# A change to a kernel

A Trainium2 kernel in raw Bass. Each change is traced through the code before it is run; then its result is given, and at the end why.

## The inputs

The reference program's inputs, by name, type and shape:

~~~text
L0_attn_hidden_states: float32 [4, 512, 256]
L0_attn_w_qkv: float32 [768, 256]
L0_attn_w_o: float32 [256, 256]
L0_ffn_router_w: float32 [256, 16]
L0_ffn_W1: float32 [16, 256, 512]
L0_ffn_W2: float32 [16, 512, 256]
~~~

## The kernel

This version passes the check below. Parts that the changes do not touch are left out, as marked.

~~~python
from contextlib import ExitStack
import concourse.bass as bass
from concourse import mybir
P = 128
B, S, H = 4, 512, 256
NH, HD = 16, 16
T = B * S
TT = T // P
QT = S // P
KC = H // P
E, F = 16, 512
FC = F // P
TOPK = 2
MOE_TILES = (TOPK * T + E * (P - 1)) // P
SLOT_TILES = T // P + 1
EPS = 1e-5
NEG = -1.0e30
HALF = 8
TURNS = B * NH // HALF
PAIRS = HALF // 2
UNITS = 5
TU = PAIRS * UNITS
ROWS = 4 * HD
VW = 2 * HD + 1
POOL_LOW = (2,)
LAG = 3
PRING = 5
SRING = 4
F32 = mybir.dt.float32
BF16 = mybir.dt.bfloat16
I32 = mybir.dt.int32
U32 = mybir.dt.uint32
ALU = mybir.AluOpType
ACT = mybir.ActivationFunctionType
X = mybir.AxisListType.X
SECOND = [[(0, 0, 0, 0)], [(0, 1, 128, 0), (0, 3, 384, 384)], [(0, 2, 256, 0), (1, 2, 256, 256)],
          [(1, 0, 0, 0)], [(1, 1, 128, 0), (1, 3, 384, 384)]]
FIRST = [[(0, 3, 0)], [(0, 2, 0), (0, 0, 384)], [(0, 1, 0), (1, 1, 256)], [(1, 3, 0)], [(1, 2, 0), (1, 0, 384)]]
W_SLOTS = 3
def post_norm_moe_layer(nc, x, xT, wqkvT, woT, router, W1, W2, out):
    ctx = ExitStack()
    with ctx:
        def sb(name, shape, dt):
            return ctx.enter_context(nc.sbuf_tensor(name, shape, dt))
        def sem(name):
            return ctx.enter_context(nc.semaphore(name))
        q_scr = nc.dram_tensor("q_scr", [TURNS, HALF, ROWS, S], BF16, kind="Internal").ap()
        k_scr = nc.dram_tensor("k_scr", [TURNS, HALF, ROWS, S], BF16, kind="Internal").ap()
        x1_scr = nc.dram_tensor("x1_scr", [T, 2 * H], BF16, kind="Internal").ap()
        slot_scr = nc.dram_tensor("slot_scr", [E * SLOT_TILES * P, 1], I32, kind="Internal").ap()
        y_scr = nc.dram_tensor("y_scr", [MOE_TILES * P, H], F32, kind="Internal").ap()
        w1 = sb("w1", [P, E, KC * 2 * F], BF16)
        w2 = sb("w2", [P, E, FC * 2 * H], BF16)
        ax = sb("ax", [P, T // P * H], F32)
        hold_v = sb("hold_v", [P, TURNS * QT * HALF * VW * 2 // 4], F32)
        hold_q = sb("hold_q", [P, 2048], F32)
        hold_w = sb("hold_w", [P, 3 * KC * F], F32)
        wqkv = sb("wqkv", [P, 2, KC, 3 * H], BF16)
        wo = sb("wo", [P, 2, KC, H], BF16)
        rout = sb("rout", [P, KC, E], F32)
        ident = sb("ident", [P, P], F32)
        identb = sb("identb", [P, P], BF16)
        maskb = sb("maskb", [P, 2 * P], BF16)
        before = sb("before", [P, P], BF16)
        onesb = sb("onesb", [P, P], BF16)
        pvs = sb("pvs", [P, 2, 2 * QT, VW], F32)
        onum = sb("onum", [P, 2 * QT, HD], F32)
        orec = sb("orec", [P, 2 * QT], F32)
        m8 = sb("m8", [P, 2, 2 * QT], F32)
# ... lines 70 to 95 left out
        hf = hw[:, 0:2048].bitcast(F32).rearrange("p (r n) -> p r n", r=2)
        hhi = hw[:, 0:2048].rearrange("p (r n two) -> p r n two", r=2, two=2)[:, :, :, 1]
        hlo = hw[:, 2048:3072].rearrange("p (r n) -> p r n", r=2)
        yg = hold_v[:, 0:4096].rearrange("p (r i k n) -> p r i k n", r=2, i=QT, k=2)
        fin = hold_w[:, 0:2048].rearrange("p (r i n) -> p r i n", r=2, i=QT)
        st = sb("st", [P, QT, 6], F32)
        mv = sb("mv", [P, QT, 2], F32)
        ve = sb("ve", [P, QT], F32)
        rstd = sb("rstd", [P, QT], F32)
        mhalf = sb("mhalf", [P, QT], F32)
        lg = sb("lg", [P, QT, E], F32)
        top = sb("top", [P, QT, 8], F32)
        topi = sb("topi", [P, QT, 8], U32)
        topf = sb("topf", [P, QT, 2], F32)
        hot = sb("hot", [P, TT, TOPK, E], F32)
        anyb = sb("anyb", [P, QT, E], BF16)
        excl = sb("excl", [P, QT, E], BF16)
        total = sb("total", [P, E], BF16)
        pree = sb("pree", [P, QT, E], F32)
        prod = sb("prod", [P, TT, TOPK, E], F32)
        posf = sb("posf", [P, TT, TOPK], F32)
        posu = sb("posu", [P, TT, TOPK], U32)
        gate = sb("gate", [P, TT, TOPK], F32)
        gtmp = sb("gtmp", [P, 2, QT], F32)
        e_i = sb("e_i", [P, E], I32)
        e_f = sb("e_f", [P, E], F32)
        eoff = sb("eoff", [P, E], F32)
        e128 = sb("e128", [P, E], F32)
        j_i = sb("j_i", [P, MOE_TILES + 1], I32)
        j_f = sb("j_f", [P, MOE_TILES + 1], F32)
        tok = sb("tok", [P, TT], I32)
        pcol_i = sb("pcol_i", [P, 1], I32)
        pcol = sb("pcol", [P, 1], F32)
        zero_i = sb("zero_i", [P, E * SLOT_TILES], I32)
        ones_f = sb("ones_f", [P, E], F32)
        cnt = sb("cnt", [P, E], F32)
        nt = sb("nt", [P, E], F32)
        binc = sb("binc", [P, E], F32)
        base = sb("base", [P, E], F32)
        delta = sb("delta", [P, E], F32)
        big = sb("big", [P, (MOE_TILES + 1) * E], F32)
        ef = sb("ef", [P, MOE_TILES + 1], F32)
        ei = sb("ei", [P, MOE_TILES + 1], I32)
        lep = sb("lep", [P, E], F32)
        used = sb("used", [P, E], F32)
        colf = sb("colf", [P, 4], F32)
        rowu = sb("rowu", [P, 1], U32)
        slots = sb("slots", [P, P], I32)
        slotf = sb("slotf", [P, P], F32)
        gidx = sb("gidx", [P, MOE_TILES + 1], U32)
        idx1 = sb("idx1", [P, 2], U32)
        idx2 = sb("idx2", [P, 2], U32)
        ps = ctx.enter_context(nc.psum_tensor("ps", [P, 8, 512], F32))
        S1B, S2B, PVB, MB = 0, 2, 6, 7
        ld_w, ld_r, ld_x1 = [sem("ld_w0"), sem("ld_w1")], sem("ld_r"), sem("ld_x1")
        ld_x = [sem(f"ld_xT{b}") for b in range(B)]
        cst = sem("cst")
        cst_v = sem("cst_v")
        zero_out = sem("zero_out")
        w_hi, w_lo, x_hi, x_lo = sem("w_hi"), sem("w_lo"), sem("x_hi"), sem("x_lo")
        qkv_rdy, qkv_hi, qkv_lo = sem("qkv_rdy"), sem("qkv_hi"), sem("qkv_lo")
        ev_out = [sem(f"ev_out{m}") for m in range(4)]
        stk_in = [sem(f"stk_in{k}") for k in range(PAIRS)]
        mrow_in = [sem(f"mrow_in{k}") for k in range(PAIRS)]
        s1_rdy, s1_max = sem("s1_rdy"), sem("s1_max")
        mT_rdy, m_hi, m_lo = sem("mT_rdy"), sem("m_hi"), sem("m_lo")
        s2_rdy, exp_done, sel_done, lo_done, pv_done = (sem("s2_rdy"), sem("exp_done"), sem("sel_done"),
                                                         sem("lo_done"), sem("pv_done"))
        lo_pool = sem("lo_pool")
        pv_cp, nrm_step, nrm_done = sem("pv_cp"), sem("nrm_step"), sem("nrm_done")
        wch_in = [sem(f"wch_in{n}") for n in range(W_SLOTS)]
        wch_hi, wch_lo = sem("wch_hi"), sem("wch_lo")
        aT_rdy, aT_hi, aT_lo, op_rdy, res_done, ln_step = (sem("aT_rdy"), sem("aT_hi"), sem("aT_lo"),
                                                           sem("op_rdy"), sem("res_done"), sem("ln_step"))
        var_rdy, rstd_rdy, x1_rdy, x1_hi, x1_lo, x1_out = (sem("var_rdy"), sem("rstd_rdy"), sem("x1_rdy"),
                                                           sem("x1_hi"), sem("x1_lo"), sem("x1_out"))
        x1T_rdy, x1T_cp, lg_rdy, rt = sem("x1T_rdy"), sem("x1T_cp"), sem("lg_rdy"), sem("rt")
        any_rdy, pre_rdy, pos_rdy, gexp_in, gexp, gate_done = (sem("any_rdy"), sem("pre_rdy"), sem("pos_rdy"),
                                                               sem("gexp_in"), sem("gexp"), sem("gate_done"))
        scat = sem("scat")
        cnt_rdy, plan, row_rdy, slot_in, slotT_in, slotT, gidx_rdy, ei_rdy = (
            sem("cnt_rdy"), sem("plan"), sem("row_rdy"), sem("slot_in"), sem("slotT_in"), sem("slotT"),
            sem("gidx_rdy"), sem("ei_rdy"))
        i_cp, go = sem("i_cp"), sem("go")
        xg_in = [sem("xg_in0"), sem("xg_in1")]
# ... lines 181 to 186 left out
        def w1_views(e, buf):
            return (W1[bass.ds(e, 1)].rearrange("e (c p) n -> p (e c) n", p=P),
                    wchunk[:, buf, :].rearrange("p (c n) -> p c n", n=F),
                    [w1[:, bass.ds(e, 1), :].rearrange("p e (c a n) -> p (e c) a n", a=2, n=F)[:, :, a, :] for a in (0, 1)])
        def w2_views(e, buf):
            return (W2[bass.ds(e, 1)].rearrange("e (c p) n -> p (e c) n", p=P),
                    wchunk[:, buf, :].rearrange("p (c n) -> p c n", n=H),
                    [w2[:, bass.ds(e, 1), :].rearrange("p e (c a n) -> p (e c) a n", a=2, n=H)[:, :, a, :] for a in (0, 1)])
        def matrix(turn, n):
            return w1_views(2 * turn + n, n) if n < 2 else w2_views(turn, n)
        A_CHUNKS = W_SLOTS * TURNS
        ALL_CHUNKS = 2 * E
# ... lines 199 to 201 left out
        def _(sp):
            def fetch(turn, n):
                src, stage, _ = matrix(turn, n)
                sp.dma_start(stage, src).then_inc(wch_in[n], 16)
# ... lines 206 to 214 left out
            sp.dma_start(slot_scr.rearrange("(p n) o -> p (n o)", p=P), zero_i[:, :]).then_inc(zero_out, 16)
            with sp.Fori(0, B) as b:
                for m in range(4):
                    scr = q_scr if m < 2 else k_scr
                    order = "u h (d e a) t -> a (u h d) e t" if m >= 2 else "u h (d a e) t -> a (u h d) e t"
                    dst = scr[bass.ds(2 * b + m % 2, 1)].rearrange(order, d=HD, a=2)
                    sp.wait_ge(qkv_lo, 6 * b + m + 1)
                    for part in range(2):
                        sp.dma_start(dst[part], ev[:, m, part, :].unsqueeze(1).to_broadcast([P, 2, S])).then_inc(ev_out[m], 16)
            def load_stack(u, k):
                sp.dma_start(qstk[0:ROWS, k, :, :],
                             q_scr[u, 2 * k:2 * k + 2].rearrange("h r t -> r h t")).then_inc(stk_in[k], 16)
                sp.dma_start(kstk[0:ROWS, k, :, :],
                             k_scr[u, 2 * k:2 * k + 2].rearrange("h r t -> r h t")).then_inc(stk_in[k], 16)
            def load_stack_dyn(u, k):
                for scr, stk in ((q_scr, qstk), (k_scr, kstk)):
                    sp.dma_start(stk[0:ROWS, k, :, :], scr[bass.ds(u, 1), 2 * k:2 * k + 2].rearrange(
                        "u h r t -> r (u h) t")).then_inc(stk_in[k], 16)
            def send_maxima(pair, k):
                sp.wait_ge(m_lo, pair + 1)
                for part in range(2):
                    sp.dma_start(qstk[ROWS + part:ROWS + part + 1, k, :, :].rearrange("o h (i q) -> o (h i) q", i=QT),
                                 mrow[:, k % 2, part, :]).then_inc(mrow_in[k], 16)
# ... lines 238 to 241 left out
            send_maxima(0, 0)
            def turn(u, last):
                for k in range(PAIRS):
                    pair = PAIRS * u + k
                    if not (last and k > 0):
                        if k > 0:
                            sp.wait_ge(s2_rdy, UNITS * pair)
                            load_stack_dyn(u + 1, k - 1)
                        else:
                            if not isinstance(u, int) or u > 0:
                                sp.wait_ge(s2_rdy, UNITS * pair)
                            load_stack_dyn(u, PAIRS - 1)
                    if not (last and k == PAIRS - 1):
                        send_maxima(pair + 1, (k + 1) % PAIRS)
                    if k > 0 and not last:
                        sp.wait_ge(wch_lo, W_SLOTS * u + k)
                        fetch(u + 1, k - 1)
            turn(0, False)
            with sp.Fori(1, TURNS - 1) as u:
                turn(u, False)
            turn(TURNS - 1, True)
            def late_fetch(n):
                if n < W_SLOTS:
                    sp.wait_ge(wch_lo, A_CHUNKS - W_SLOTS + n + 1)
                else:
                    sp.wait_ge(wch_lo, A_CHUNKS + n - W_SLOTS + 1)
                src, stage, _ = w2_views(E // 2 + n, n % W_SLOTS)
                sp.dma_start(stage, src).then_inc(wch_in[n % W_SLOTS], 16)
            def residual(b):
                if b > 0:
                    sp.wait_ge(res_done, 2 * b)
                sp.dma_start(xres, x[b * S:(b + 1) * S, :].rearrange("(i p) n -> p i n", p=P)).then_inc(ld_x1, 16)
# ... lines 274 to 278 left out
            for b in range(B):
                sp.wait_ge(x1_lo, b + 1)
                sp.dma_start(x1_scr[b * S:(b + 1) * S, :].rearrange("(i p) n -> p i n", p=P), x1hl).then_inc(x1_out, 16)
                if b + 1 < B:
                    residual(b + 1)
                for n in range(W_SLOTS + 2 * b, min(W_SLOTS + 2 * b + 2, E // 2)):
                    late_fetch(n)
            with sp.Fori(0, MOE_TILES // 2) as jj:
                for k in range(2):
                    sp.wait_ge(y_cp, 2 * jj + k + 1)
                    sp.dma_start(y_scr[bass.ds((2 * jj + k) * P, P), :], ysb[:, k, :]).then_inc(y_out[k], 16)
            sp.wait_ge(y_cp, MOE_TILES)
            sp.dma_start(y_scr[(MOE_TILES - 1) * P:, :], ysb[:, 0, :]).then_inc(y_out[0], 16)
            for b in range(B):
                sp.wait_ge(fin_rdy, b + 1)
# ... lines 294 to 298 left out
        def _(pool):
            n = [0]
            def made(ins):
                ins.then_inc(cst, 1)
                n[0] += 1
                pool.wait_ge(cst, n[0])
# ... lines 305 to 336 left out
            def split_low(views, c):
                _, stage, (high, low) = views
                pool.wait_ge(wch_hi, c + 1)
                pool.tensor_tensor(low, stage, high, ALU.subtract).then_inc(wch_lo, 1)
# ... lines 341 to 346 left out
            def late_low(n):
                split_low(w2_views(E // 2 + n, n % W_SLOTS), A_CHUNKS + n)
            def norm_factor(b):
                pool.wait_ge(var_rdy, b + 1)
                pool.tensor_tensor(rstd[:, :], ve[:, :], mhalf[:, :], ALU.pow).then_inc(rstd_rdy, 1)
            def place_tokens(b):
                pool.wait_ge(pos_rdy, b + 1)
                for i in range(QT):
                    for k in range(TOPK):
                        t = QT * b + i
                        pool.indirect_dma_start(slot_scr, bass.IndirectOffsetOnAxis(ap=posu[:, t, k:k + 1], axis=0),
                                                tok[:, t:t + 1], None).then_inc(scat, 16)
            pool.wait_ge(zero_out, 16)
            norm_factor(0)
# ... lines 361 to 368 left out
            pool.indirect_dma_start(slots[0:MOE_TILES + 1, :], None, slot_scr.rearrange("(r n) o -> r (n o)", n=P),
                                    bass.IndirectOffsetOnAxis(ap=rowu[0:MOE_TILES + 1, 0:1], axis=0)).then_inc(slot_in, 16)
            pool.wait_ge(gidx_rdy, 1)
            pool.wait_ge(x1_out, 16 * B)
            def gather(j, k, first):
                if not first:
                    pool.wait_ge(xgT_rdy, j - 1)
                    pool.wait_ge(xg_in[k], 16 * (j // 2) if isinstance(j, int) else 8 * (j - k))
                pool.tensor_copy(idx1[:, k:k + 1], gidx[:, bass.ds(j, 1)]).then_inc(i_cp, 1)
                pool.wait_ge(i_cp, j + 1)
                pool.sem_inc(go, 1)
                pool.indirect_dma_start(xg[:, k, :], None, x1_scr,
                                        bass.IndirectOffsetOnAxis(ap=idx1[:, k:k + 1], axis=0)).then_inc(xg_in[k], 16)
            for k in range(2):
                gather(k, k, True)
# ... lines 384 to 386 left out
            gather(MOE_TILES - 1, 0, False)
            pool.wait_ge(y_out[0], 16 * (MOE_TILES // 2 + 1))
            pool.wait_ge(y_out[1], 16 * (MOE_TILES // 2))
            for t in range(TT):
                if t == 2 * QT or t == 3 * QT:
                    pool.wait_ge(f_step, 6 * QT * (t // QT - 1))
                for k in range(TOPK):
                    pool.indirect_dma_start(yg[:, t // QT % 2, t % QT, k, :], None, y_scr,
                                            bass.IndirectOffsetOnAxis(ap=posu[:, t, k:k + 1], axis=0)).then_inc(yg_in[t // QT % 2], 16)
        @block.scalar
        def _(act):
# ... lines 398 to 416 left out
            def maxima_high(pair, k, wait_sent):
                act.wait_ge(mT_rdy, pair + 1)
                if wait_sent is not None:
                    act.wait_ge(mrow_in[(k - 2) % PAIRS], wait_sent)
                act.mul(mrow[:, k % 2, 0, :], ps[0:2 * QT, MB, 0:P], -1.0).then_inc(m_hi, 1)
            def pv_copy(pair, k):
                act.wait_ge(pv_done, UNITS * (pair + 1))
                if not (isinstance(pair, int) and pair < 2):
                    act.wait_ge(nrm_done, pair - 1)
                act.copy(pvs[:, k % 2, :, :], ps[:, PVB, 0:2 * QT * VW].rearrange("p (a c) -> p a c", c=VW)).then_inc(pv_cp, 1)
            maxima_high(0, 0, None)
            def turn(u, first, last):
                for k in range(PAIRS):
                    pair = PAIRS * u + k
# ... lines 431 to 452 left out
            def attention_high(b):
                for c in range(KC):
                    act.wait_ge(aT_rdy, KC * b + c + 1)
                    act.wait_ge(op_rdy, 2 * b)
                    act.copy(aT[:, 0, c, :], ps[:, c, :]).then_inc(aT_hi, 1)
            attention_high(0)
            for b in range(B):
# ... lines 460 to 470 left out
                for n in (2 * b, 2 * b + 1):
# ... lines 472 to 474 left out
                    act.copy(high, stage).then_inc(wch_hi, 1)
            def expert_tile(j, k, free):
                act.wait_ge(h_rdy, j + 1)
                if free:
                    act.wait_ge(y_rdy, j - 1)
                act.activation(hf[:, k, :], ps[:, 2 + k, :], ACT.Silu).then_inc(h_act, 1)
            def result(j, k, free):
                act.wait_ge(y_rdy, j + 1)
                if free:
                    act.wait_ge(y_out[k], 8 * (j - k))
                act.copy(ysb[:, k, :], ps[:, 4 + k, 0:H]).then_inc(y_cp, 1)
# ... lines 486 to 500 left out
        def _(dve):
# ... lines 502 to 514 left out
            dve.wait_ge(cst_v, 3)
            dve.tensor_scalar(eoff[:, :], e_f[:, :], float(SLOT_TILES * P), None, ALU.mult).then_inc(cst_v, 1)
            dve.tensor_scalar(e128[:, :], e_f[:, :], float(P), None, ALU.mult).then_inc(cst_v, 1)
            with dve.Fori(0, B) as b:
                for m in range(4):
                    dve.wait_ge(qkv_hi, 6 * b + m + 1)
                    dve.tensor_tensor(ev[:, m, 1, :], ps[:, m, :], ev[:, m, 0, :], ALU.subtract).then_inc(qkv_lo, 1)
                for v in range(2):
                    dve.wait_ge(qkv_hi, 6 * b + 4 + v + 1)
                    for i in range(2):
                        vs = vst[:, bass.ds(2 * b, 2), 2 * v + i, :, :]
                        ins = dve.tensor_tensor(vs[:, :, :, HD:2 * HD],
                                                ps[:, 4 + v, i * H:(i + 1) * H].rearrange("p (f h d) -> p f h d", f=2, d=HD),
                                                vs[:, :, :, 0:HD], ALU.subtract)
                    ins.then_inc(qkv_lo, 1)
            def unit_max(g, k, n, wait_m8):
                dve.wait_ge(s1_rdy, g + 1)
                if n == 0 and wait_m8 is not None:
                    dve.wait_ge(mT_rdy, wait_m8)
                bank = S1B + (UNITS * k + n) % 2
                m = m8[:, k % 2, :]
                if n == 2:
                    ins = dve.tensor_reduce(m.rearrange("p (h i) -> p h i", i=QT)[:, :, 1],
                                            ps[:, bank, :].rearrange("p (h n) -> p h n", h=2), X, ALU.max)
                else:
                    for h, i, c in FIRST[n]:
                        ins = dve.tensor_reduce(m[:, h * QT + i:h * QT + i + 1], ps[:, bank, c:c + (i + 1) * P], X, ALU.max)
                ins.then_inc(s1_max, 1)
            def maxima_low(pair, k):
                dve.wait_ge(m_hi, pair + 1)
                dve.scalar_tensor_tensor(mrow[:, k % 2, 1, :], ps[0:2 * QT, MB, 0:P], -1.0, mrow[:, k % 2, 0, :],
                                         ALU.mult, ALU.subtract).then_inc(m_lo, 1)
            def low_part(g, slot):
                dve.wait_ge(sel_done, g + 1)
                dve.tensor_tensor(plo[:, slot, :], pf[:, slot, :], phi[:, slot, :], ALU.subtract).then_inc(lo_done, 1)
            def normalise(pair, u, k):
                dve.wait_ge(pv_cp, pair + 1)
                if not (isinstance(pair, int) and pair == 0):
                    dve.wait_ge(nrm_done, pair)
                v = pvs[:, k % 2, :, :]
                dve.reciprocal(orec[:, :], v[:, :, 2 * HD]).then_inc(nrm_step, 1)
                dve.tensor_tensor(onum[:, :, :], v[:, :, 0:HD], v[:, :, HD:2 * HD], ALU.add).then_inc(nrm_step, 1)
                dve.wait_ge(nrm_step, 2 * pair + 2)
                dst = at[:, bass.ds(u, 1), :, 2 * k * HD:2 * (k + 1) * HD].rearrange("p u i (h d) -> p (u i) h d", d=HD)
                dve.tensor_tensor(dst, onum[:, :, :].rearrange("p (i h) d -> p i h d", h=2),
                                  orec[:, :].rearrange("p (i h) -> p i h", h=2).unsqueeze(3).to_broadcast([P, QT, 2, HD]),
                                  ALU.mult).then_inc(nrm_done, 1)
            for n in range(UNITS):
                unit_max(n, 0, n, None)
            maxima_low(0, 0)
            for n in range(UNITS):
                unit_max(UNITS + n, 1, n, None)
            def turn(u, first, last):
                for k in range(PAIRS):
                    pair = PAIRS * u + k
                    for n in range(UNITS):
                        g = TU * u + UNITS * k + n
                        if not (last and k >= 2):
                            unit_max(g + 2 * UNITS, (k + 2) % PAIRS, n, pair + 1)
                        if n == 2 and not (last and k == PAIRS - 1):
                            maxima_low(pair + 1, (k + 1) % PAIRS)
                        if n not in POOL_LOW:
                            low_part(g, (UNITS * k + n) % PRING)
                        if n == UNITS - 1 and not (first and k == 0):
                            normalise(pair - 1, u if k > 0 else u - 1, (k - 1) % PAIRS)
            turn(0, True, False)
            with dve.Fori(1, TURNS - 1) as u:
                turn(u, False, False)
            turn(TURNS - 1, False, True)
            normalise(PAIRS * TURNS - 1, TURNS - 1, PAIRS - 1)
            kr = [0]
            def chain(ins):
                kr[0] += 1
                ins.then_inc(rt, 1)
                dve.wait_ge(rt, kr[0])
            def attention_low(b):
                for c in range(KC):
                    dve.wait_ge(aT_hi, KC * b + c + 1)
                    dve.tensor_tensor(aT[:, 1, c, :], ps[:, c, :], aT[:, 0, c, :], ALU.subtract).then_inc(aT_lo, 1)
            def residual(b):
# ... lines 595 to 606 left out
                dve.wait_ge(ln_step, 2 * QT * (b + 1))
                dve.tensor_scalar(ve[:, :], mv[:, :, 1], EPS, None, ALU.add).then_inc(var_rdy, 1)
            attention_low(0)
            residual(0)
            for b in range(B):
# ... lines 612 to 640 left out
                    chain(dve.tensor_tensor(excl[:, i, :], excl[:, i - 1, :], anyb[:, i - 1, :], ALU.add))
                dve.tensor_tensor(total[:, :], excl[:, QT - 1, :], anyb[:, QT - 1, :], ALU.add).then_inc(any_rdy, 1)
                if b + 1 < B:
                    residual(b + 1)
                dve.wait_ge(gexp, b + 1)
                chain(dve.tensor_scalar(gtmp[:, 0, :], gtmp[:, 1, :], 1.0, None, ALU.add))
                chain(dve.reciprocal(gate[:, tiles, 0], gtmp[:, 0, :]))
                dve.tensor_tensor(gate[:, tiles, 1], gate[:, tiles, 0], gtmp[:, 1, :], ALU.mult).then_inc(gate_done, 1)
                dve.wait_ge(pre_rdy, b + 1)
                chain(dve.tensor_tensor(pree[:, :, :], ps[:, 7, 0:QT * E].rearrange("p (i e) -> p i e", e=E),
                                        eoff[:, :].unsqueeze(1).to_broadcast([P, QT, E]), ALU.add))
                for i in range(TOPK):
                    ins = dve.tensor_tensor(prod[:, 0:QT, i, :], hb[:, :, i, :], pree[:, :, :], ALU.mult)
                chain(ins)
                chain(dve.tensor_reduce(posf[:, tiles, :], prod[:, 0:QT, :, :], X, ALU.add))
                dve.tensor_copy(posu[:, tiles, :], posf[:, tiles, :]).then_inc(pos_rdy, 1)
            kk = [0]
            def step(ins):
                kk[0] += 1
                ins.then_inc(plan, 1)
                dve.wait_ge(plan, kk[0])
            J = MOE_TILES + 1
            dve.wait_ge(cnt_rdy, 1)
            step(dve.tensor_copy(cnt[:, :], ps[:, 6, 0:E]))
            cmp = big[:, 0:E * E].rearrange("p (e m) -> p e m", m=E)
            step(dve.tensor_tensor(cmp, cnt[:, :].unsqueeze(2).to_broadcast([P, E, E]),
                                   e128[:, :].unsqueeze(1).to_broadcast([P, E, E]), ALU.is_gt))
            step(dve.tensor_reduce(nt[:, :], cmp, X, ALU.add))
            step(dve.tensor_tensor_scan(binc[:, :], ones_f[:, :], nt[:, :], 0.0, ALU.mult, ALU.add))
            step(dve.tensor_scalar(lep[:, :], binc[:, :], pcol[:, 0:1], None, ALU.is_le))
            dve.tensor_reduce(colf[:, 0:1], lep[:, :], X, ALU.add).then_inc(plan, 1)
            kk[0] += 1
            step(dve.tensor_tensor(used[:, :], lep[:, :], nt[:, :], ALU.mult))
            step(dve.tensor_reduce(colf[:, 1:2], used[:, :], X, ALU.add))
            step(dve.tensor_scalar(colf[:, 2:3], colf[:, 0:1], float(E - 1), float(SLOT_TILES), ALU.min, ALU.mult))
            step(dve.tensor_tensor(colf[:, 3:4], pcol[:, :], colf[:, 1:2], ALU.subtract))
            step(dve.tensor_scalar(colf[:, 3:4], colf[:, 3:4], float(SLOT_TILES - 1), None, ALU.min))
            dve.tensor_tensor(rowu[:, :], colf[:, 2:3], colf[:, 3:4], ALU.add).then_inc(row_rdy, 1)
            le = big[:, :].rearrange("p (j e) -> p j e", e=E)
            step(dve.tensor_tensor(le, binc[:, :].unsqueeze(1).to_broadcast([P, J, E]),
                                   j_f[:, :].unsqueeze(2).to_broadcast([P, J, E]), ALU.is_le))
            step(dve.tensor_reduce(ef[:, :], le, X, ALU.add))
            dve.tensor_scalar(ei[:, :], ef[:, :], float(E - 1), None, ALU.min).then_inc(ei_rdy, 1)
            step(dve.tensor_tensor(base[:, :], binc[:, :], nt[:, :], ALU.subtract))
            step(dve.scalar_tensor_tensor(delta[:, :], base[:, :], float(P), eoff[:, :], ALU.mult, ALU.subtract))
            step(dve.tensor_tensor(prod[:, :, :, :].rearrange("p t k e -> p (t k) e"),
                                   hot[:, :, :, :].rearrange("p t k e -> p (t k) e"),
                                   delta[:, :].unsqueeze(1).to_broadcast([P, TT * TOPK, E]), ALU.mult))
            pd = prod[:, :, :, :].rearrange("p t k e -> p (t k e)")[:, 0:1]
            tmp = big[:, 0:TT * TOPK]
            step(dve.tensor_reduce(tmp, prod[:, :, :, :].rearrange("p t k e -> p (t k) e"), X, ALU.add))
            dve.wait_ge(scat, 16 * TT * TOPK)
            step(dve.tensor_tensor(posu[:, :, :].rearrange("p t k -> p (t k)"), posf[:, :, :].rearrange("p t k -> p (t k)"),
                                   tmp, ALU.add))
            dve.wait_ge(slot_in, 16)
            dve.tensor_copy(slotf[0:J, :], slots[0:J, :]).then_inc(slotT_in, 1)
            dve.wait_ge(slotT, 1)
            dve.tensor_copy(gidx[:, :], ps[:, 7, 0:J]).then_inc(gidx_rdy, 1)
            def tokens(j, k, free):
                dve.wait_ge(xgT_rdy, j + 1)
                if free:
                    dve.wait_ge(h_rdy, j - 1)
                dve.tensor_copy(xgT[:, k, :], ps[:, k, 0:256].bitcast(BF16)).then_inc(xgT_cp, 1)
            def hidden(j, k):
                dve.wait_ge(h_act, j + 1)
                dve.tensor_tensor(hlo[:, k, :], hf[:, k, :], hhi[:, k, :], ALU.subtract).then_inc(h_lo, 1)
            tokens(0, 0, False)
            tokens(1, 1, False)
            hidden(0, 0)
            tokens(2, 0, True)
            with dve.Fori(0, MOE_TILES // 2 - 1) as jj:
                hidden(2 * jj + 1, 1)
                tokens(2 * jj + 3, 1, True)
                hidden(2 * jj + 2, 0)
                tokens(2 * jj + 4, 0, True)
            hidden(MOE_TILES - 2, 1)
            hidden(MOE_TILES - 1, 0)
            for b in range(B):
                f = fin[:, b % 2, :, :]
                if b >= 2:
                    dve.wait_ge(fin_out[b % 2], 16)
                dve.wait_ge(yg_in[b % 2], 16 * TOPK * QT * (b // 2 + 1))
                s0 = 6 * QT * b
                for i in range(QT):
                    t = QT * b + i
# ... lines 726 to 738 left out
                dve.wait_ge(f_step, s0 + 4 * QT)
                dve.tensor_scalar(ve[:, :], mv[:, :, 1], EPS, None, ALU.add).then_inc(fvar, 1)
                dve.wait_ge(fstd, b + 1)
                dve.reciprocal(rstd[:, :], rstd[:, :]).then_inc(f_step, QT)
# ... lines 743 to 749 left out
        def _(pe):
            def three(dst, lhsT, rhs, first=True, last=True):
                terms = [(a, r, c) for c in range(KC) for a, r in ((0, 0), (0, 1), (1, 0))]
                for n, (a, r, c) in enumerate(terms):
                    ins = pe.matmul(dst, lhsT(a, c), rhs(r, c), start=(n == 0), stop=(n == len(terms) - 1))
                return ins
            pe.wait_ge(w_lo, 1)
            def project(b, first):
                pe.wait_ge(x_lo, b + 1)
                cols = bass.ds(b * S, S)
                for m in range(4):
                    if not first:
                        pe.wait_ge(qkv_lo, 6 * b + m - 5)
                    three(ps[:, m, :], lambda a, c: wqkv[:, a, c, m * P:(m + 1) * P],
                          lambda r, c: xTs[:, r, c, cols]).then_inc(qkv_rdy, 1)
                for v in range(2):
                    if not first:
                        pe.wait_ge(qkv_lo, 6 * b + 4 + v - 5)
                    for i in range(2):
                        ins = three(ps[:, 4 + v, i * H:(i + 1) * H],
                                    lambda a, c: xTs[:, a, c, bass.ds(b * S + (2 * v + i) * P, P)],
                                    lambda r, c: wqkv[:, r, c, 2 * H:3 * H])
                    ins.then_inc(qkv_rdy, 1)
            project(0, True)
            with pe.Fori(1, B) as b:
                project(b, False)
            pe.wait_ge(cst, 17)
            pe.wait_ge(qkv_lo, 6 * B)
            def first_pass(g, k, n, loaded):
                if loaded is not None and n == 0:
                    pe.wait_ge(stk_in[k], loaded)
                if not (isinstance(g, int) and g < 2):
                    pe.wait_ge(s1_max, g - 1)
                bank = ps[:, S1B + (UNITS * k + n) % 2, :]
                for h, i, c in FIRST[n]:
                    w = (i + 1) * P
                    pe.matmul(bank[:, c:c + w], qstk[0:ROWS, k, h, i * P:w], kstk[0:ROWS, k, h, 0:w], start=True, stop=False)
                    ins = pe.matmul(bank[:, c + i * P:c + w], identb[:, :], maskb[:, 0:P], start=False, stop=True)
                ins.then_inc(s1_rdy, 1)
            def second_pass(g, k, n):
                if not (isinstance(g, int) and g < SRING):
                    pe.wait_ge(exp_done, g - SRING + 1)
                bank = ps[:, S2B + (UNITS * k + n) % SRING, :]
                for h, kt, q, c in SECOND[n]:
                    ins = pe.matmul(bank[:, c:c + S - q], kstk[0:ROWS + 2, k, h, kt * P:(kt + 1) * P],
                                    qstk[0:ROWS + 2, k, h, q:S], start=True, stop=True)
                ins.then_inc(s2_rdy, 1)
            def transpose_maxima(pair, k):
                pe.wait_ge(s1_max, UNITS * (pair + 1))
                if not (isinstance(pair, int) and pair < 1):
                    pe.wait_ge(m_lo, pair)
                pe.transpose(ps[0:2 * QT, MB, 0:P], m8[:, k % 2, :], ident[:, :]).then_inc(mT_rdy, 1)
            def times_v(g, u, k, n):
                pair = PAIRS * u + k
                if n in POOL_LOW:
                    pe.wait_ge(lo_pool, len(POOL_LOW) * pair + POOL_LOW.index(n) + 1)
                else:
                    pe.wait_ge(lo_done, (UNITS - len(POOL_LOW)) * pair + len([m for m in range(n) if m not in POOL_LOW]) + 1)
                if n == 0 and not (isinstance(g, int) and g == 0):
                    pe.wait_ge(pv_cp, PAIRS * u + k)
                slot = (UNITS * k + n) % PRING
                blocks = [(h, kt, q + c2 * P, c + c2 * P) for h, kt, q, c in SECOND[n] for c2 in range((S - q) // P)]
                for e, (h, kt, q, c) in enumerate(blocks):
                    o = (q // P * 2 + h) * VW
                    for p in (phi, plo):
                        ins = pe.matmul(ps[:, PVB, o:o + VW], p[:, slot, c:c + P],
                                        vst[:, bass.ds(u, 1), kt, 2 * k + h, :].rearrange("p o c -> p (o c)"),
                                        start=(n == 0 and e == 0 and p is phi),
                                        stop=(n == UNITS - 1 and e == len(blocks) - 1 and p is plo),
                                        skip_group_check=True)
                ins.then_inc(pv_done, 1)
# ... lines 821 to 823 left out
            for n in range(UNITS):
                first_pass(UNITS + n, 1, n, 32)
            def turn(u, first, last):
                for k in range(PAIRS):
                    pair = PAIRS * u + k
                    for n in range(UNITS):
# ... lines 830 to 832 left out
                        second_pass(g, k, n)
                        if not (last and k >= 2):
                            first_pass(g + 2 * UNITS, (k + 2) % PAIRS, n, 32 * (u + (1 if k < 2 else 2)))
                        if n == 1 and not (last and k == PAIRS - 1):
                            transpose_maxima(pair + 1, (k + 1) % PAIRS)
                        back = UNITS * k + n - LAG
                        if back >= 0:
                            times_v(TU * u + back, u, back // UNITS, back % UNITS)
                        elif not first:
                            times_v(TU * u + back, u - 1, PAIRS - 1, back % UNITS)
            turn(0, True, False)
            with pe.Fori(1, TURNS - 1) as u:
                turn(u, False, False)
            turn(TURNS - 1, False, True)
            for back in range(TU - LAG, TU):
                times_v(TU * (TURNS - 1) + back, TURNS - 1, PAIRS - 1, back % UNITS)
# ... lines 849 to 851 left out
            def turn_attention(b):
                for c in range(KC):
                    if b > 0:
                        pe.wait_ge(aT_lo, KC * b)
                    for i in range(QT):
                        ins = pe.transpose(ps[:, c, i * P:(i + 1) * P], at[:, 2 * b + c, i, :], ident[:, :])
                    ins.then_inc(aT_rdy, 1)
            def project_out(b):
                pe.wait_ge(aT_lo, KC * (b + 1))
                if b > 0:
                    pe.wait_ge(res_done, 2 * b)
                for g in range(2):
                    for i in range(2 * g, 2 * g + 2):
                        ins = three(ps[:, 2 + g, (i % 2) * H:(i % 2 + 1) * H],
                                    lambda a, c: aT[:, a, c, i * P:(i + 1) * P], lambda r, c: wo[:, r, c, :])
                    ins.then_inc(op_rdy, 1)
            turn_attention(0)
            project_out(0)
            for b in range(B):
                pe.wait_ge(x1_rdy, QT * (b + 1))
                for c in range(KC):
                    if b > 0:
                        pe.wait_ge(x1T_cp, KC * (b - 1) + c + 1)
                    for i in range(QT):
                        ins = pe.transpose(ps[:, 4 + c, i * P:(i + 1) * P], x1[:, QT * b + i, c * P:(c + 1) * P], ident[:, :])
                    ins.then_inc(x1T_rdy, 1)
                if b + 1 < B:
                    turn_attention(b + 1)
                pe.wait_ge(x1T_cp, KC * (b + 1))
                for i in range(QT):
                    for c in range(KC):
                        ins = pe.matmul(ps[:, 6, i * E:(i + 1) * E], x1T[:, c, i * P:(i + 1) * P], rout[:, c, :],
                                        start=(c == 0), stop=(c == KC - 1))
                ins.then_inc(lg_rdy, 1)
                if b + 1 < B:
                    project_out(b + 1)
                pe.wait_ge(any_rdy, b + 1)
                pe.matmul(ps[:, 7, 0:QT * E], before[:, :], anyb[:, :, :].rearrange("p i e -> p (i e)"), start=True, stop=False)
                pe.matmul(ps[:, 7, 0:QT * E], onesb[:, :], excl[:, :, :].rearrange("p i e -> p (i e)"),
                          start=False, stop=True).then_inc(pre_rdy, 1)
            pe.wait_ge(gate_done, B)
            pe.matmul(ps[:, 6, 0:E], onesb[:, :], total[:, :], start=True, stop=True).then_inc(cnt_rdy, 1)
            J = MOE_TILES + 1
            pe.wait_ge(slotT_in, 1)
            pe.transpose(ps[:, 7, 0:J], slotf[0:J, :], ident[0:J, 0:J]).then_inc(slotT, 1)
            pe.wait_ge(wch_lo, ALL_CHUNKS)
            pe.wait_ge(ei_rdy, 1)
            def turn_tokens(j, k, free):
                pe.wait_ge(xg_in[k], 8 * (j - k) + 16)
                if free:
                    pe.wait_ge(xgT_cp, j - 1)
                for c in range(4):
                    ins = pe.transpose(ps[:, k, c * P // 2:(c + 1) * P // 2].bitcast(BF16), xg[:, k, c * P:(c + 1) * P], identb[:, :])
                ins.then_inc(xgT_rdy, 1)
            def expert(j):
                return pe.value_load(ei[0:1, bass.ds(j, 1)], min_val=0, max_val=E - 1)
            def through_w1(j, k, e, free):
                pe.wait_ge(xgT_cp, j + 1)
                if free:
                    pe.wait_ge(h_act, j - 1)
                terms = [(a, r, c) for c in range(KC) for a, r in ((0, 0), (0, 1), (1, 0))]
                for f in range(FC):
                    for n, (a, r, c) in enumerate(terms):
                        o = (2 * c + a) * F + f * P
                        ins = pe.matmul(ps[:, 2 + k, f * P:(f + 1) * P],
                                        w1[:, bass.ds(e, 1), o:o + P].rearrange("p o n -> p (o n)"),
                                        xgT[:, k, (r * KC + c) * P:(r * KC + c + 1) * P],
                                        start=(n == 0), stop=(n == len(terms) - 1))
                ins.then_inc(h_rdy, 1)
            def through_w2(j, k, e, free):
                pe.wait_ge(h_lo, j + 1)
                if free:
                    pe.wait_ge(y_cp, j - 1)
                terms = [(c, h, r) for c in range(FC) for h, r in ((hhi, 0), (hhi, 1), (hlo, 0))]
                for n, (c, h, r) in enumerate(terms):
                    o = (2 * c + r) * H
                    ins = pe.matmul(ps[:, 4 + k, 0:H], h[:, k, c * P:(c + 1) * P],
                                    w2[:, bass.ds(e, 1), o:o + H].rearrange("p o n -> p (o n)"),
                                    start=(n == 0), stop=(n == len(terms) - 1))
                ins.then_inc(y_rdy, 1)
            carry = [pe.alloc_register("expert_even"), pe.alloc_register("expert_odd")]
            def hand_over(*e):
                for reg, v in zip(carry, e):
                    pe.reg_mov(reg, v)
            def two_tiles(jj, e0, e1, free):
                turn_tokens(2 * jj + 2, 0, True)
                through_w1(2 * jj + 1, 1, e1, free)
                e2 = expert(2 * jj + 2)
                through_w2(2 * jj, 0, e0, free)
                last = isinstance(jj, int) and 2 * jj + 3 > MOE_TILES - 1
                if not last:
                    turn_tokens(2 * jj + 3, 1, True)
                through_w1(2 * jj + 2, 0, e2, True)
                e3 = None if last else expert(2 * jj + 3)
                through_w2(2 * jj + 1, 1, e1, free)
                return e2, e3
            e0 = expert(0)
            turn_tokens(0, 0, False)
            turn_tokens(1, 1, False)
            e1 = expert(1)
            through_w1(0, 0, e0, False)
            hand_over(*two_tiles(0, e0, e1, False))
            with pe.Fori(1, MOE_TILES // 2 - 1) as jj:
                e0, e1 = (pe.snap(reg, min_val=0, max_val=E - 1) for reg in carry)
                hand_over(*two_tiles(jj, e0, e1, True))
            e0, e1 = (pe.snap(reg, min_val=0, max_val=E - 1) for reg in carry)
            e2, _ = two_tiles(MOE_TILES // 2 - 1, e0, e1, True)
            through_w2(MOE_TILES - 1, 0, e2, True)
def kernel(L0_attn_hidden_states, L0_attn_w_qkv, L0_attn_w_o, L0_ffn_router_w, L0_ffn_W1, L0_ffn_W2):
    import numpy as np
    import concourse.bacc as bacc
    from concourse.bass_utils import run_bass_kernel_spmd
    x = np.ascontiguousarray(L0_attn_hidden_states).reshape(T, H)
    arrays = {
        "x_dram": x,
        "xT_dram": np.ascontiguousarray(x.T),
        "wqkvT_dram": np.ascontiguousarray(np.asarray(L0_attn_w_qkv).T),
        "woT_dram": np.ascontiguousarray(np.asarray(L0_attn_w_o).T),
        "router_dram": np.ascontiguousarray(L0_ffn_router_w),
        "W1_dram": np.ascontiguousarray(L0_ffn_W1),
        "W2_dram": np.ascontiguousarray(L0_ffn_W2),
    }
    nc = bacc.Bacc("TRN2", target_bir_lowering=False, num_devices=1)
    args = [nc.dram_tensor(n, a.shape, mybir.dt.from_np(a.dtype), kind="ExternalInput").ap() for n, a in arrays.items()]
    out = nc.dram_tensor("out_dram", (T, H), F32, kind="ExternalOutput").ap()
    post_norm_moe_layer(nc, *args, out)
    r = run_bass_kernel_spmd(nc, [arrays], core_ids=[0])
    return r.results[0]["out_dram"].reshape(B, S, H)
~~~

## The check

Each version is built for the chip and then run in the instruction-level simulator with its race detector on. The run must end, and the outputs must be finite and agree with the reference within bounds. A version can fail by a data race, a semaphore race, a deadlock, NaN or inf, wrong values, a read of memory that it has not written, or a refusal by the build. The simulator fills memory that was never written with NaN and refuses most reads of bytes that still belong to an earlier tile.

## Change 1, to the kernel above

~~~diff
--- before.py
+++ after.py
@@ -24,6 +24,7 @@
 VW = 2 * HD + 1
 POOL_LOW = (2,)
 LAG = 3
+STEPS = 4
 PRING = 5
 SRING = 4
 F32 = mybir.dt.float32
@@ -135,7 +136,7 @@
         delta = sb("delta", [P, E], F32)
         big = sb("big", [P, (MOE_TILES + 1) * E], F32)
         ef = sb("ef", [P, MOE_TILES + 1], F32)
-        ei = sb("ei", [P, MOE_TILES + 1], I32)
+        ei = sb("ei", [P, MOE_TILES + 3], I32)
         lep = sb("lep", [P, E], F32)
         used = sb("used", [P, E], F32)
         colf = sb("colf", [P, 4], F32)
@@ -680,7 +681,7 @@
             step(dve.tensor_tensor(le, binc[:, :].unsqueeze(1).to_broadcast([P, J, E]),
                                    j_f[:, :].unsqueeze(2).to_broadcast([P, J, E]), ALU.is_le))
             step(dve.tensor_reduce(ef[:, :], le, X, ALU.add))
-            dve.tensor_scalar(ei[:, :], ef[:, :], float(E - 1), None, ALU.min).then_inc(ei_rdy, 1)
+            dve.tensor_scalar(ei[:, 2:], ef[:, :], float(E - 1), None, ALU.min).then_inc(ei_rdy, 1)
             step(dve.tensor_tensor(base[:, :], binc[:, :], nt[:, :], ALU.subtract))
             step(dve.scalar_tensor_tensor(delta[:, :], base[:, :], float(P), eoff[:, :], ALU.mult, ALU.subtract))
             step(dve.tensor_tensor(prod[:, :, :, :].rearrange("p t k e -> p (t k) e"),
@@ -903,8 +904,6 @@
                 for c in range(4):
                     ins = pe.transpose(ps[:, k, c * P // 2:(c + 1) * P // 2].bitcast(BF16), xg[:, k, c * P:(c + 1) * P], identb[:, :])
                 ins.then_inc(xgT_rdy, 1)
-            def expert(j):
-                return pe.value_load(ei[0:1, bass.ds(j, 1)], min_val=0, max_val=E - 1)
             def through_w1(j, k, e, free):
                 pe.wait_ge(xgT_cp, j + 1)
                 if free:
@@ -929,34 +928,31 @@
                                     w2[:, bass.ds(e, 1), o:o + H].rearrange("p o n -> p (o n)"),
                                     start=(n == 0), stop=(n == len(terms) - 1))
                 ins.then_inc(y_rdy, 1)
-            carry = [pe.alloc_register("expert_even"), pe.alloc_register("expert_odd")]
-            def hand_over(*e):
-                for reg, v in zip(carry, e):
-                    pe.reg_mov(reg, v)
-            def two_tiles(jj, e0, e1, free):
-                turn_tokens(2 * jj + 2, 0, True)
-                through_w1(2 * jj + 1, 1, e1, free)
-                e2 = expert(2 * jj + 2)
-                through_w2(2 * jj, 0, e0, free)
-                last = isinstance(jj, int) and 2 * jj + 3 > MOE_TILES - 1
-                if not last:
-                    turn_tokens(2 * jj + 3, 1, True)
-                through_w1(2 * jj + 2, 0, e2, True)
-                e3 = None if last else expert(2 * jj + 3)
-                through_w2(2 * jj + 1, 1, e1, free)
-                return e2, e3
-            e0 = expert(0)
+            def tile_step(j, k, e0, e1):
+                known = isinstance(j, int)
+                if not (known and j + 2 >= MOE_TILES):
+                    turn_tokens(j + 2, k, True)
+                if not (known and j + 1 >= MOE_TILES):
+                    through_w1(j + 1, 1 - k, e1, not (known and j < 1))
+                through_w2(j, k, e0, not (known and j < 2))
+            number = [pe.alloc_register(f"expert{n}") for n in range(STEPS + 1)]
+            def experts(j, count):
+                pe.load(number[:count], ei[0:1, bass.ds(j + 2, count)])
+                return [pe.snap(reg, min_val=0, max_val=E - 1) for reg in number[:count]]
+            e = experts(0, 3)
             turn_tokens(0, 0, False)
             turn_tokens(1, 1, False)
-            e1 = expert(1)
-            through_w1(0, 0, e0, False)
-            hand_over(*two_tiles(0, e0, e1, False))
-            with pe.Fori(1, MOE_TILES // 2 - 1) as jj:
-                e0, e1 = (pe.snap(reg, min_val=0, max_val=E - 1) for reg in carry)
-                hand_over(*two_tiles(jj, e0, e1, True))
-            e0, e1 = (pe.snap(reg, min_val=0, max_val=E - 1) for reg in carry)
-            e2, _ = two_tiles(MOE_TILES // 2 - 1, e0, e1, True)
-            through_w2(MOE_TILES - 1, 0, e2, True)
+            through_w1(0, 0, e[0], False)
+            tile_step(0, 0, e[0], e[1])
+            tile_step(1, 1, e[1], e[2])
+            with pe.Fori(0, (MOE_TILES - 3) // STEPS) as jj:
+                e = experts(STEPS * jj + 2, STEPS + 1)
+                for n in range(STEPS):
+                    tile_step(STEPS * jj + 2 + n, n % 2, e[n], e[n + 1])
+            done = 2 + (MOE_TILES - 3) // STEPS * STEPS
+            e = experts(done, MOE_TILES - done)
+            for n in range(MOE_TILES - done):
+                tile_step(done + n, n % 2, e[n], e[min(n + 1, len(e) - 1)])
 def kernel(L0_attn_hidden_states, L0_attn_w_qkv, L0_attn_w_o, L0_ffn_router_w, L0_ffn_W1, L0_ffn_W2):
     import numpy as np
     import concourse.bacc as bacc
~~~

### Trace

1. Hunks in order.
   - `STEPS = 4` is added as a constant.
   - `ei` grows from MOE_TILES + 1 to MOE_TILES + 3 I32 columns (8 more bytes per partition).
   - The DVE write moves to `ei[:, 2:]`, with the same `ei_rdy` increment.
   - `expert(j)`, the per-tile `value_load`, is removed.
   - `carry`, `hand_over`, `two_tiles` and their prologue, loop and tail are replaced by `tile_step`, by `number` (five registers) and by `experts(j, count)`. The last loads several registers from `ei[0:1, j + 2 ...]`. The new PE loop makes `(MOE_TILES - 3) // STEPS` trips and is followed by a static tail.
   - Touched through the helpers are banks 0 to 5 of `ps`, and `xg_in`, `xgT_rdy`, `xgT_cp`, `h_rdy`, `h_act`, `h_lo`, `y_rdy`, `y_cp`.

2. Constants. T = 2048, so TOPK * T = 4096, and E * (P - 1) = 2032. The sum 6128 // 128 gives MOE_TILES = 47, so the tiles are 0 to 46. J = 48. The new `ei` has 50 columns.

3. Do the shapes of the DVE write agree? `ei[:, 2:]` has 48 columns and `ef` has 48. The start is 8 bytes into the row, a multiple of the 4-byte element, which satisfies the alignment rule of the Trainium skill's SBUF page. The instruction has one SBUF tensor input and an SBUF output. This closes.

4. Does PE read columns of `ei` that nobody wrote? Columns 0 and 1 are never written.
   - `experts(0, 3)` reads columns 2 to 4.
   - Loop trip jj reads from column 4 * jj + 4, five columns: 4 to 8 on trip 0, 24 to 28 on trip 5, 44 to 48 on trip 10.
   - The tail has done = 2 + 11 * 4 = 46, and `experts(46, 1)` reads column 48.

   All lie in 2 to 49, which were written before `ei_rdy`. PE passes `pe.wait_ge(ei_rdy, 1)` before the first load. Column j + 2 holds tile j's expert, so e[n] matches tile j. This closes.

5. Can a register be overwritten while its value is needed? Each trip loads five values, used as e[0] to e[4]. The fifth, for tile 4 * jj + 6, is reloaded by the next trip as its first. Uses of the old snaps come earlier in PE's program than the reload, and `snap` is called anew after each load. Nothing is carried through registers any more, so removing `hand_over` loses no value. The form `pe.load(number[:count], ...)` with several registers is a builder call whose limits are not printed; nothing in the code contradicts it.

6. Prologue against the old order.
   - Old: tokens 0, tokens 1, w1(0), tokens 2, w1(1), w2(0), tokens 3, w1(2), w2(1).
   - New: `tile_step(0, 0)` gives turn_tokens(2, 0), through_w1(1, 1), through_w2(0, 0). `tile_step(1, 1)` gives turn_tokens(3, 1), through_w1(2, 0), through_w2(1, 1).

   The order is the same. The free flags are w1(1) False, w1(2) True, w2(0) and w2(1) False, as before. The removed block carried no semaphore wait except those inside the helpers, which are still called.

7. Loop, first trip jj = 0: j = 2, 3, 4, 5 with k = 0, 1, 0, 1.
   - j = 2 runs turn_tokens(4, 0), which waits `xg_in[0]` >= 8 * 4 + 16 = 48 (gathers 0, 2, 4) and `xgT_cp` >= 3.
   - Then through_w1(3, 1) waits `xgT_cp` >= 4 and `h_act` >= 2.
   - Then through_w2(2, 0) waits `h_lo` >= 3 and `y_cp` >= 1.

   Bank parity follows the tile. A middle trip, jj = 5, has j = 22 to 25; at j = 25, turn_tokens(27, 1) waits `xg_in[1]` >= 8 * 26 + 16 = 224, which is 14 gathers of odd tiles 1 to 27. Each bank keeps its guard. This closes.

8. Does the last trip stay within the tiles? The trip count is (47 - 3) // 4 = 11, so jj ends at 10 and j = 42, 43, 44, 45.
   - The guard `if not (known and j + 2 >= MOE_TILES)` skips only when `known = isinstance(j, int)`. Inside `pe.Fori`, j is an expression of jj, so `known` is False and turn_tokens is emitted for every n, the last trip included.
   - j = 44 asks for tile 46, which exists.
   - j = 45 asks for turn_tokens(47, 1), and there is no tile 47.

   The old code left this call out with `last`, true at the static jj = 22, where 2 * 22 + 3 = 47 > 46.

9. What does turn_tokens(47, 1) wait for? `pe.wait_ge(xg_in[k], 8 * (j - k) + 16)` becomes `xg_in[1]` >= 8 * 46 + 16 = 384, or 24 completed gathers into slot 1. Odd tiles below 47 are 1, 3, ..., 45, which is 23 tiles and 368.
   - The pool's gather loop is left out (lines 384 to 386), so its bounds are not visible.
   - The printed lines around it are the two first gathers and then `gather(MOE_TILES - 1, 0, False)`, tile 46 into slot 0.
   - The pool's later waits, `y_out[0]` >= 16 * 24 and `y_out[1]` >= 16 * 23, agree with 24 even and 23 odd tiles.
   - The old PE's largest slot-1 wait was for tile 45, namely 8 * 44 + 16 = 368, so the passing code never needed a 24th increment.

   On this count the wait is never met.

10. Can the missing increment come later? After the gather of tile 46 the pool waits `y_out[0]` >= 384, whose 24th store follows `y_cp` >= 47. ACT's `result` for tile 46 needs `y_rdy` >= 47, which PE gives only in through_w2(46, 0), in the tail behind the blocked turn_tokens(47, 1). In the same `tile_step(45, ...)`, through_w1(46) and through_w2(45) are also behind it. The DVE therefore stops at `hidden(45)` or `hidden(46)` at latest, and the SP at `y_cp`. After the hidden loop the pool has no further gather into slot 1 of `xg`. Nothing breaks the wait.

11. The tail, were it reached: `tile_step(46, 0, e[0], e[0])` is known. 48 >= 47 and 47 >= 47 skip the first two calls, and through_w2(46, 0, e[0], True) runs. It is sound on its own.

12. Is anything met before the wait? Through j = 44 all waits and banks match the old schedule (steps 6 and 7), and the `ei` reads are written and ordered (step 4). The remaining doubt is whether the builder accepts the multi-register load, and no printed line speaks against it. The stop at tile 47 is certain on every schedule, given 23 odd gathers. The forecast is that PE hangs on `xg_in[1]` >= 384 in trip 10, and the other engines wait behind it.

Verdict before the run: it deadlocks (chance of passing: 3 in 100).

### Result

The version deadlocked.

~~~text
DeadlockException: Deadlock detected!
simulate(): machine quiescent with 17 timeline(s) still parked — deadlock:
  core 0 I-1423: parked on SemWait { wait: SyncWait { sync_type: semaphore, id: 186, ant_name: Some("h_rdy"), wait_mode: sem_ge_reg, wait_value: None, wait_reg: Some("Activation_tmp_1420") }, receive_overhead_ns: 4 }
  core 0 I-2408: parked on SemWait { wait: SyncWait { sync_type: semaphore, id: 187, ant_name: Some("h_act"), wait_mode: sem_ge_imm, wait_value: Some(47), wait_reg: None }, receive_overhead_ns: 7 }
  core 0 I-5402: parked on SemWait { wait: SyncWait { sync_type: semaphore, id: 183, ant_name: Some("xg_in1"), wait_mode: sem_ge_reg, wait_value: None, wait_reg: Some("PE_tmp_5241") }, receive_overhead_ns: 12 }
[cut]
~~~

## Trying a fix

Steps 8 and 9 found it: in the cut message, I-5402 is PE's `xg_in1` wait, from `turn_tokens(47, 1)`. The `h_act` 47 line is `hidden(46)`, starved behind it. A repair must end the loop by j = 44, leaving j = 45 to the static guard.

~~~diff
--- before.py
+++ after.py
@@ -946,9 +946,9 @@
             tile_step(0, 0, e[0], e[1])
             tile_step(1, 1, e[1], e[2])
-            with pe.Fori(0, (MOE_TILES - 3) // STEPS) as jj:
+            with pe.Fori(0, (MOE_TILES - 4) // STEPS) as jj:
                 e = experts(STEPS * jj + 2, STEPS + 1)
                 for n in range(STEPS):
                     tile_step(STEPS * jj + 2 + n, n % 2, e[n], e[n + 1])
-            done = 2 + (MOE_TILES - 3) // STEPS * STEPS
+            done = 2 + (MOE_TILES - 4) // STEPS * STEPS
             e = experts(done, MOE_TILES - done)
             for n in range(MOE_TILES - done):
~~~

The loop now makes 43 // 4 = 10 trips and ends at j = 41; `done` is 42. The static tail covers 42 to 46, and its guards omit tokens 47 and `through_w1(47)`. `experts(42, 5)` reads columns 44 to 48 and fills exactly the five registers. The order of tiles matches the passing kernel. The remaining risk is a fault past the old stop, or register pressure in the longer tail; both seem small. Chance of passing: 91 in 100.

The patched version passed the check.

The run confirms that the shorter loop removes the stop and that nothing behind it fails in the simulator; the patched version was not run on a chip. The patch cures the fault. It gives up one loop trip, tiles 42 to 45, to the static tail, and keeps the grouped loads. "A repair must end the loop by j = 44" is too strong: a runtime condition on the last trip's look-ahead is another place.

## Why change 1 failed

The rule comes from the code: `known = isinstance(j, int)` lets a `tile_step` guard omit a call only when j is a Python integer, and in `pe.Fori` it is a runtime expression. Before the change the loop ended at jj = 21, which asks at most for tile 45; the static call after it asked for tile 46 and left out tile 47.

A chip would hang too (not run): the Trainium skill's page on debugging hangs lists unsatisfiable semaphore waits as a cause.

The trace in hindsight. The forecast of a deadlock was right. Steps 8 and 9 decided it, and both hold.

Step 9 rested partly on the left-out gather loop, and said so; its count came from the printed `y_out` waits and the old largest wait of 368. Step 10 left `hidden(45)` or `hidden(46)` open, and the wait for `h_act` at 47 fixes it at `hidden(46)`.

The result settles step 5's doubt about the load of several registers: the build accepted it, and the patched version keeps it. The trace named no second fault, and the run of the patched version showed none.

To carry over. When a loop body moves into a runtime loop with guards that test for Python integers, work out the last trip's furthest look-ahead index and check that every tile it asks for is really produced.
